# Tail of the last image: order of the closing matmuls, the final residual adds, and the queues of the last stores

A Trainium2 kernel in raw Bass, reviewed for correctness before it was run.

## The reference

~~~python
import numpy as np
import jax
import jax.numpy as jnp
def _softmax(x, axis=-1):
    return jax.nn.softmax(x, axis=axis)
def _gelu(x):
    return jax.nn.gelu(x, approximate=True)
def _silu(x):
    return jax.nn.silu(x)
def _sigmoid(x):
    return jax.nn.sigmoid(x)
def _layernorm(x, axis=-1, eps=1e-05):
    m = jnp.mean(x, axis=axis, keepdims=True)
    v = jnp.var(x, axis=axis, keepdims=True)
    return (x - m) / jnp.sqrt(v + eps)
def _scatter_add(tgt, idx, src, axis=0):
    return tgt.at[idx].add(src)
def _segment_sum(src, seg, n):
    return jax.ops.segment_sum(src, seg, n)
kernel_name = 'mk_conv_preact_d1_conv_nchw128_r4_928f8c'
def setup_inputs(seed: int=0):
    np.random.seed(seed)
    _w = jnp.asarray
    def _rec_inputs():
        import jax
        import jax.numpy as jnp
        _gk = jax.random.key(seed)
        x = -7.109e-05 + 0.9999 * jax.random.normal(jax.random.fold_in(_gk, 1), (8, 32, 64, 64), jnp.float32)
        return x
    x = _rec_inputs()
    def _L0_conv_setup():
        import jax, jax.numpy as jnp
        import numpy as np
        B, C, H, W = (8, 32, 64, 64)
        KERNELS = [1, 3, 5]
        def _dwconv(x, w, k):
            return jax.lax.conv_general_dilated(x, w, window_strides=(1, 1), padding=[(k // 2, k // 2), (k // 2, k // 2)], dimension_numbers=('NCHW', 'OIHW', 'NCHW'), feature_group_count=x.shape[1])
        key = jax.random.key(seed)
        ks = jax.random.split(key, 5)
        x = jax.random.normal(ks[0], (B, C, H, W), jnp.float32)
        w1 = jax.random.normal(ks[1], (4 * C, 1, 1, 1), jnp.float32) * 0.2
        w3 = jax.random.normal(ks[2], (4 * C, 1, 3, 3), jnp.float32) * 0.1
        w5 = jax.random.normal(ks[3], (4 * C, 1, 5, 5), jnp.float32) * 0.05
        w_proj = jax.random.normal(ks[4], (4 * C, 12 * C, 1, 1), jnp.float32) * 0.02
        return {'x': x, 'w1': w1, 'w3': w3, 'w5': w5, 'w_proj': w_proj}
    _L0_conv_all = _L0_conv_setup()
    _L0_conv_in = {k: v for k, v in _L0_conv_all.items() if k in ('w1', 'w3', 'w5', 'w_proj')}
    del _L0_conv_all
    return {'x': x, 'L0_conv_w1': _L0_conv_in['w1'], 'L0_conv_w3': _L0_conv_in['w3'], 'L0_conv_w5': _L0_conv_in['w5'], 'L0_conv_w_proj': _L0_conv_in['w_proj']}
def reference(x, L0_conv_w1, L0_conv_w3, L0_conv_w5, L0_conv_w_proj):
    import jax
    import jax.numpy as jnp
    def _L0_conv_ref(x, w1, w3, w5, w_proj):
        import jax, jax.numpy as jnp
        import numpy as np
        B, C, H, W = (8, 32, 64, 64)
        KERNELS = [1, 3, 5]
        def _dwconv(x, w, k):
            return jax.lax.conv_general_dilated(x, w, window_strides=(1, 1), padding=[(k // 2, k // 2), (k // 2, k // 2)], dimension_numbers=('NCHW', 'OIHW', 'NCHW'), feature_group_count=x.shape[1])
        xd = jnp.concatenate([x[:, :, 0::2, 0::2], x[:, :, 0::2, 1::2], x[:, :, 1::2, 0::2], x[:, :, 1::2, 1::2]], axis=1)
        feats = jnp.concatenate([_dwconv(xd, w1, 1), _dwconv(xd, w3, 3), _dwconv(xd, w5, 5)], axis=1)
        y = jnp.einsum('bchw,oc->bohw', feats, w_proj[:, :, 0, 0])
        c = y.shape[1] // 4
        ll, lh, hl, hh = jnp.split(y, 4, axis=1)
        out = jnp.zeros((y.shape[0], c, y.shape[2] * 2, y.shape[3] * 2), y.dtype)
        out = out.at[:, :, 0::2, 0::2].set(ll).at[:, :, 0::2, 1::2].set(lh).at[:, :, 1::2, 0::2].set(hl).at[:, :, 1::2, 1::2].set(hh)
        return out
    def _gn(v, G=32, eps=1e-05):
        B_, C_, H_, W_ = v.shape
        g = v.reshape(B_, G, C_ // G, H_, W_)
        m = jnp.mean(g, axis=(2, 3, 4), keepdims=True)
        s = jnp.var(g, axis=(2, 3, 4), keepdims=True)
        return ((g - m) / jnp.sqrt(s + eps)).reshape(v.shape)
    def _ln_c(v, eps=1e-06):
        m = jnp.mean(v, axis=1, keepdims=True)
        s = jnp.var(v, axis=1, keepdims=True)
        return (v - m) / jnp.sqrt(s + eps)
    def _ln_t(v, eps=1e-05):
        m = jnp.mean(v, axis=-1, keepdims=True)
        s = jnp.var(v, axis=-1, keepdims=True)
        return (v - m) / jnp.sqrt(s + eps)
    def _to_tokens(v):
        B_, C_, H_, W_ = v.shape
        return v.reshape(B_, C_, H_ * W_).transpose(0, 2, 1)
    def _from_tokens(t, like):
        B_, C_, H_, W_ = like.shape
        return t.transpose(0, 2, 1).reshape(B_, C_, H_, W_)
    x = x + _L0_conv_ref(_gn(x), L0_conv_w1, L0_conv_w3, L0_conv_w5, L0_conv_w_proj)
    return x
_drawn_inputs = setup_inputs
def setup_inputs(seed=0):
    import zlib
    import numpy as np
    out = dict(_drawn_inputs(seed))
    spreads = {}
    factors = {}
    for name, (base, spread) in spreads.items():
        noise = np.random.default_rng([zlib.crc32(name.encode()), seed]).standard_normal(out[name].shape)
        drawn = base * np.exp(spread * noise) if base else spread * noise
        out[name] = jnp.asarray(drawn.astype(out[name].dtype))
    for name, factor in factors.items():
        out[name] = (out[name] * factor).astype(out[name].dtype)
    return out
~~~

## The kernel before

This version passed the check below.

~~~python
from contextlib import ExitStack
import concourse.bass as bass
from concourse import mybir
ALU = mybir.AluOpType
ACT = mybir.ActivationFunctionType
F32 = mybir.dt.float32
F32R = mybir.dt.float32r
B, C, H, W = 8, 32, 64, 64
PH, PW = H // 2, W // 2
P = 4 * C
HALF = P // 2
PAIRS = B // 2
EPS = 1e-5
BANK_ROWS = 512 // PW
BANKS = PH // BANK_ROWS
PITCH = PW + 2
G_ROWS = PH + 4
G_SIZE = G_ROWS * PITCH + 4
S_SIZE = PH * PITCH + 4
INNER = [(0, 0)] + [(dy, dx) for dy in (-1, 0, 1) for dx in (-1, 0, 1) if (dy, dx) != (0, 0)]
RING = [(dy, dx) for dy in range(-2, 3) for dx in range(-2, 3) if max(abs(dy), abs(dx)) == 2]
EXTRA = [(1, 2), (-1, 2), (1, -2)]
EXTRA_OF = {0: EXTRA}
POOL_TAPS = [(0, 2), (-2, -2), (-2, 2), (2, -2), (2, 2), (-2, -1), (2, 1)]
POOL_N = [5, 5, 5, 6, 6, 6, 6, 6]
POOL_OF = [POOL_TAPS[:n] for n in POOL_N]
DVE_FIRST = (0, -2)
DVE_OF = [[DVE_FIRST] + [t for t in RING if t not in POOL_OF[b] + EXTRA_OF.get(b, []) + [DVE_FIRST]]
          for b in range(B)]
PE_TAPS = INNER + EXTRA
N_INNER, N_PE = len(INNER), len(PE_TAPS)
N_PROD = [len(taps) - 1 for taps in POOL_OF]
PROD_SIZE = max((PH - abs(dy)) * (PW - abs(dx)) for taps in POOL_OF for dy, dx in taps[1:])
LATE = (0, 1)
ADD_X_AT = [(4, 2), (6, 2), (7, 4)]
N_PADS = 7
PRODS = 10
TOP = BANK_ROWS + 1
WARM = (2, 2)
SUMS = 3
SLOTS = 4
def products_before(b):
    return sum(N_PROD[:b])
def steps_before(b):
    return sum(len(DVE_OF[n]) - 1 for n in range(b))
def w5_col(tap):
    return (tap[0] + 2) * 5 + tap[1] + 2
W3_AT, W1_AT = 25, 34
N_COEF = 35
def w3_col(tap):
    return W3_AT + (tap[0] + 1) * 3 + tap[1] + 1
def span(d, lo, hi):
    return max(lo, -d), min(hi, PH - d)
def build(nc, x, w1, w3, w5, wp, out):
    with ExitStack() as ctx:
        def sb(name, shape, dt):
            return ctx.enter_context(nc.sbuf_tensor(name, shape, dt))
        def ps(name, shape):
            return ctx.enter_context(nc.psum_tensor(name, shape, F32))
        def sem(name):
            return ctx.enter_context(nc.semaphore(name))
        X = sb("X", [P, PAIRS, PH, W], F32)
        Y = sb("Y", [P, 2, PH, PW, 2], F32)
        G = sb("G", [P, SLOTS, G_SIZE], F32)
        HI = sb("HI", [P, SLOTS, S_SIZE], F32R)
        LO = sb("LO", [P, SLOTS, S_SIZE], F32R)
        RING_SUM = sb("RING_SUM", [P, SUMS, PH, PW], F32)
        PROD = sb("PROD", [P, PRODS, PROD_SIZE], F32)
        F = sb("F", [P, 2, PH * PW], F32)
        wp_sb = sb("wp_sb", [P, 3 * P], F32)
        w_sb = sb("w_sb", [P, N_COEF], F32)
        coef = sb("coef", [P, N_COEF], F32)
        wpT = sb("wpT", [P, 3, P], F32)
        weff = sb("weff", [P, N_PE, P], F32)
        whi = sb("whi", [P, N_PE, P], F32R)
        wlo = sb("wlo", [P, N_PE, P], F32R)
        ident = sb("ident", [P, P], F32)
        ident_ph = sb("ident_ph", [P, P], F32)
        wp_ph = sb("wp_ph", [P, 3, P], F32)
        avg = sb("avg", [P, P], F32)
        mhalf = sb("mhalf", [P, PAIRS], F32)
        st = sb("st", [P, PAIRS, 4, 6], F32)
        agg = sb("agg", [P, PAIRS, 2], F32)
        dev = sb("dev", [P, PAIRS], F32)
        dev2 = sb("dev2", [P, PAIRS], F32)
        vare = sb("vare", [P, PAIRS], F32)
        rstd = sb("rstd", [P, PAIRS], F32)
        nbias = sb("nbias", [P, PAIRS], F32)
        YP = ps("YP", [P, 2, PH * PW])
        ACC = ps("ACC", [P, PH, PW])
        WT_PS = ps("WT_PS", [P, 512])
        SMALL = ps("SMALL", [P, 512])
        COEF_PS = SMALL[:, 0:N_COEF]
        COMB = [bank[:, 40:40 + 2 * PAIRS].rearrange("p (t s) -> p t s", s=2) for bank in (SMALL, SMALL, WT_PS, WT_PS)]
        x_loaded = [sem(f"x_loaded{t}") for t in range(PAIRS)]
        x_top = sem("x_top")
        wp_loaded, w_loaded = sem("wp_loaded"), sem("w_loaded")
        const_step, pads_zero = sem("const_step"), sem("pads_zero")
        permuted, g_top, hi_top = sem("permuted"), sem("g_top"), sem("hi_top")
        wt_ready, coef_ready = sem("wt_ready"), sem("coef_ready")
        wpT_ready, coef_copied = sem("wpT_ready"), sem("coef_copied")
        w5_scaled, weff_step = sem("w5_scaled"), sem("weff_step")
        whi_ready, wlo_ready, extra_ready = sem("whi_ready"), sem("wlo_ready"), sem("extra_ready")
        extra_low_ready = sem("extra_low_ready")
        bn_done, agg_done, comb_done = sem("bn_done"), sem("agg_done"), sem("comb_done")
        stat_step, rstd_done, stats_ready = sem("stat_step"), sem("rstd_done"), sem("stats_ready")
        stat_step_in = sem("stat_step_in")
        g_ready, hi_ready = sem("g_ready"), sem("hi_ready")
        neg_ready = sem("neg_ready")
        lo_ready = [sem(f"lo_ready{b}") for b in range(B)]
        first_prod, prod_ready, prod_added = sem("first_prod"), sem("prod_ready"), sem("prod_added")
        acc_step, late_done, f_ready = sem("acc_step"), sem("late_done"), sem("f_ready")
        last_bank = sem("last_bank")
        inner_done, conv_done, y_copied = sem("inner_done"), sem("conv_done"), sem("y_copied")
        half_added, last_added, stored = sem("half_added"), sem("last_added"), sem("stored")
        row_added = [sem(f"row_added{t}") for t in range(PAIRS - 1)]
        def image(tile, b, at, rows):
            size = rows * PITCH
            return tile[:, b % SLOTS, at:at + size].rearrange("p (r c) -> p r c", c=PITCH)
        def g_image(b, r0=0, r1=PH):
            return image(G, b, (2 + r0) * PITCH, r1 - r0)[:, :, 2:PITCH]
        def g_tap(b, tap, full=False):
            dy, dx = tap
            v = image(G, b, (2 + dy) * PITCH + 2 + dx, PH)[:, :, 0:PW]
            (r0, r1), (c0, c1) = ((0, PH), (0, PW)) if full else (span(dy, 0, PH), span(dx, 0, PW))
            return v[:, r0:r1, c0:c1]
        def part(tile, tap):
            (r0, r1), (c0, c1) = span(tap[0], 0, PH), span(tap[1], 0, PW)
            return tile[:, r0:r1, c0:c1]
        def prod(b, k):
            (r0, r1), (c0, c1) = span(POOL_OF[b][k + 1][0], 0, PH), span(POOL_OF[b][k + 1][1], 0, PW)
            return PROD[:, (products_before(b) + k) % PRODS, 0:(r1 - r0) * (c1 - c0)].rearrange("p (r c) -> p r c", c=c1 - c0)
        def s_image(tile, b, r0=0, r1=PH):
            return image(tile, b, r0 * PITCH, r1 - r0)[:, :, 2:PITCH]
        def of5(tap):
            return coef[:, w5_col(tap):w5_col(tap) + 1]
        block = ctx.enter_context(nc.Block())
        def load_x(eng, t, s, r0, r1):
            for par in range(2):
                for i in range(2):
                    p0 = HALF * par + C * i
                    src = x[2 * t + par].rearrange("c (h i) w -> i c h w", i=2)[i]
                    eng.dma_start(X[p0:p0 + C, t, r0:r1, :], src[:, r0:r1, :]).then_inc(s, 16)
        @block.sync
        def _(sp):
            load_x(sp, 0, x_top, 0, PH // 2)
            load_x(sp, 0, x_loaded[0], PH // 2, PH)
            for t in range(1, PAIRS):
                load_x(sp, t, x_loaded[t], 0, PH)
            def store(b, r0, r1):
                t, par = b // 2, b % 2
                for i in range(2):
                    p0 = HALF * par + C * i
                    dst = out[b].rearrange("c (h i) w -> i c h w", i=2)[i]
                    sp.dma_start(dst[:, r0:r1, :], X[p0:p0 + C, t, r0:r1, :]).then_inc(stored, 16)
            for t in range(PAIRS - 1):
                sp.wait_ge(row_added[t], 16)
                store(2 * t, 0, PH)
                store(2 * t + 1, 0, PH)
            for half in range(2):
                sp.wait_ge(half_added, half + 1)
                store(B - 2, half * BANK_ROWS, (half + 1) * BANK_ROWS)
            for half in range(2):
                sp.wait_ge(last_added, 2 * half + 2)
                store(B - 1, half * BANK_ROWS, (half + 1) * BANK_ROWS)
            sp.wait_ge(stored, 16 * (2 * B + 4))
        @block.gpsimd
        def _(pool):
            pool.memset(ident[:, :], 0.0).then_inc(const_step, 1)
            pool.memset(avg[:, :], 0.0).then_inc(const_step, 1)
            pool.wait_ge(const_step, 2)
            pool.affine_select(out=ident[:, :], in_=ident[:, :], compare_op=ALU.not_equal, fill=1.0,
                               base=0, pattern=[[-1, P]], channel_multiplier=1).then_inc(const_step, 1)
            pool.affine_select(out=avg[:, :], in_=avg[:, :], compare_op=ALU.not_equal, fill=0.5,
                               base=0, pattern=[[-1, P]], channel_multiplier=1).then_inc(const_step, 1)
            a = avg[:, :].rearrange("p (b i c) -> p b i c", b=2, i=2)
            for i in range(2):
                pool.wait_ge(const_step, 4 + i)
                pool.affine_select(out=a[:, :, i, :], in_=a[:, :, i, :], compare_op=ALU.not_equal, fill=0.5,
                                   base=-C * (1 - i), pattern=[[-HALF, 2], [-1, C]],
                                   channel_multiplier=1).then_inc(const_step, 1)
            pool.memset(mhalf[:, :], -0.5).then_inc(const_step, 1)
            for tile in (HI, LO):
                v = tile[:, :, 0:PH * PITCH].rearrange("p b (r c) -> p b r c", c=PITCH)
                pool.memset(v[:, :, :, 0:2].bitcast(F32), 0.0).then_inc(pads_zero, 1)
                pool.memset(tile[:, :, PH * PITCH:S_SIZE].bitcast(F32), 0.0).then_inc(pads_zero, 1)
            v = G[:, :, 0:G_ROWS * PITCH].rearrange("p b (r c) -> p b r c", c=PITCH)
            pool.memset(v[:, :, 2:PH + 2, 0:2], 0.0).then_inc(pads_zero, 1)
            pool.memset(G[:, :, 0:2 * PITCH], 0.0).then_inc(pads_zero, 1)
            pool.memset(G[:, :, (PH + 2) * PITCH:G_SIZE], 0.0).then_inc(pads_zero, 1)
            def inv_std(n, a, b):
                pool.wait_ge(const_step, 7)
                pool.wait_ge(stat_step, n)
                pool.tensor_tensor(rstd[:, a:b], vare[:, a:b], mhalf[:, a:b], ALU.pow).then_inc(rstd_done, 1)
            def sum_ring(b):
                pool.wait_ge(hi_ready, b + 1)
                if b == 0:
                    pool.tensor_tensor(s_image(LO, b), g_image(b), s_image(HI, b).bitcast(F32),
                                       ALU.subtract).then_inc(lo_ready[0], 1)
                else:
                    pool.wait_ge(pads_zero, N_PADS)
                    pool.wait_ge(neg_ready, b)
                    at, size = 2 * PITCH + 2, PH * PITCH - 2
                    pool.dma_start(LO[:, b % SLOTS, 2:2 + size], G[:, b % SLOTS, at:at + size],
                                   accum_op=ALU.add).then_inc(lo_ready[b], 16)
                pool.wait_ge(first_prod, b + 1)
                for k in range(N_PROD[b]):
                    pool.wait_ge(prod_ready, products_before(b) + k + 1)
                    if k > 0:
                        pool.wait_ge(prod_added, products_before(b) + k)
                    dst = part(RING_SUM[:, b % SUMS, :, :], POOL_OF[b][k + 1])
                    pool.tensor_tensor(dst, dst, prod(b, k), ALU.add).then_inc(prod_added, 1)
                    if (b, k) in ADD_X_AT:
                        add_x(ADD_X_AT.index((b, k)))
            def add_x(t):
                pool.wait_ge(y_copied, 4 * (t + 1))
                pool.dma_start(X[:, t, :, :].rearrange("p h w -> p (h w)"),
                               Y[:, t % 2, :, :, :].rearrange("p h w j -> p (h w j)"),
                               accum_op=ALU.add).then_inc(row_added[t], 16)
            inv_std(1, 0, 1)
            pool.wait_ge(extra_ready, 1)
            pool.tensor_tensor(wlo[:, N_INNER:N_PE, :], weff[:, N_INNER:N_PE, :],
                               whi[:, N_INNER:N_PE, :].bitcast(F32), ALU.subtract).then_inc(extra_low_ready, 1)
            pool.wait_ge(whi_ready, 1)
            pool.tensor_tensor(wlo[:, 0:N_INNER, :], weff[:, 0:N_INNER, :],
                               whi[:, 0:N_INNER, :].bitcast(F32), ALU.subtract).then_inc(wlo_ready, 1)
            sum_ring(0)
            inv_std(2, 1, 2)
            for b in range(1, B):
                sum_ring(b)
                if b == 1:
                    inv_std(3, 2, PAIRS)
            pool.wait_ge(y_copied, 2 * (B - 1))
            for half in range(2):
                rows = slice(half * BANK_ROWS, (half + 1) * BANK_ROWS)
                xr = X[0:HALF, PAIRS - 1, rows, :].rearrange("p h w -> p (h w)")
                yr = Y[0:HALF, (PAIRS - 1) % 2, rows, :, :].rearrange("p h w j -> p (h w j)")
                pool.tensor_tensor(xr, xr, yr, ALU.add).then_inc(half_added, 1)
        @block.scalar
        def _(act):
            act.dma_start(wp_sb[:, :], wp.rearrange("o c a b -> o (c a b)")).then_inc(wp_loaded, 16)
            act.dma_start(w_sb[:, 0:W3_AT], w5.rearrange("c a h w -> c (a h w)")).then_inc(w_loaded, 16)
            act.dma_start(w_sb[:, W3_AT:W1_AT], w3.rearrange("c a h w -> c (a h w)")).then_inc(w_loaded, 16)
            act.dma_start(w_sb[:, W1_AT:N_COEF], w1.rearrange("c a h w -> c (a h w)")).then_inc(w_loaded, 16)
            act.wait_ge(wt_ready, 1)
            for k in range(3):
                act.activation(wpT[:, k, :].rearrange("p (j i o) -> p j i o", j=2, i=2),
                               WT_PS[:, k * P:(k + 1) * P].rearrange("p (i j o) -> p j i o", j=2, i=2),
                               ACT.Copy).then_inc(wpT_ready, 1)
            act.wait_ge(wpT_ready, 3)
            act.wait_ge(coef_copied, 1)
            def scale_w5(n0, n1):
                for n in range(n0, n1):
                    act.activation(weff[:, n, :], wpT[:, 2, :], ACT.Copy,
                                   scale=of5(PE_TAPS[n])).then_inc(w5_scaled, 1)
            scale_w5(0, N_PE)
            act.wait_ge(w5_scaled, N_PE)
            act.activation(whi[:, N_INNER:N_PE, :], weff[:, N_INNER:N_PE, :], ACT.Copy).then_inc(extra_ready, 1)
            def normalise(b, r0, r1, done):
                if b >= SLOTS:
                    act.wait_ge(f_ready, b - SLOTS + 1)
                    act.wait_ge(lo_ready[b - SLOTS], 16 if b > SLOTS else 1)
                t, p0 = b // 2, HALF * (b % 2)
                rows = X[p0:p0 + HALF, t, r0:r1, :].rearrange("p h (w j) -> p h w j", j=2)
                for j in range(2):
                    act.activation(g_image(b, r0, r1)[HALF * j:HALF * (j + 1)], rows[:, :, :, j], ACT.Identity,
                                   bias=nbias[p0:p0 + HALF, t:t + 1],
                                   scale=rstd[p0:p0 + HALF, t:t + 1]).then_inc(done, 1)
            def split(b):
                act.wait_ge(g_ready, 2 * b + 2)
                if b >= SLOTS:
                    act.wait_ge(inner_done, b - SLOTS + 1)
                act.activation(s_image(HI, b), g_image(b), ACT.Copy).then_inc(hi_ready, 1)
                act.wait_ge(hi_ready, b + 1)
                act.activation(s_image(LO, b), s_image(HI, b).bitcast(F32), ACT.Copy,
                               scale=-1.0).then_inc(neg_ready, 1)
            def products(b):
                if b - SUMS in LATE:
                    act.wait_ge(f_ready, b - SUMS + 1)
                elif b > SUMS:
                    act.wait_ge(acc_step, steps_before(b - SUMS) + 1)
                act.activation(RING_SUM[:, b % SUMS, :, :], g_tap(b, POOL_OF[b][0], True), ACT.Copy,
                               scale=of5(POOL_OF[b][0])).then_inc(first_prod, 1)
                for k in range(N_PROD[b]):
                    if products_before(b) + k >= PRODS:
                        act.wait_ge(prod_added, products_before(b) + k - PRODS + 1)
                    act.activation(prod(b, k), g_tap(b, POOL_OF[b][k + 1]), ACT.Copy,
                                   scale=of5(POOL_OF[b][k + 1])).then_inc(prod_ready, 1)
            def copy_y(b):
                act.wait_ge(conv_done, b + 1)
                if b >= 4:
                    act.wait_ge(row_added[b // 2 - 2], 16)
                p0 = HALF * (b % 2)
                for j in range(2):
                    act.activation(Y[p0:p0 + HALF, b // 2 % 2, :, :, j],
                                   YP[HALF * j:HALF * (j + 1), b % 2, :].rearrange("p (h w) -> p h w", w=PW),
                                   ACT.Copy).then_inc(y_copied, 1)
            act.wait_ge(pads_zero, N_PADS)
            act.wait_ge(stats_ready, 1)
            normalise(0, 0, TOP, g_top)
            act.wait_ge(g_top, 2)
            act.activation(s_image(HI, 0, 0, TOP), g_image(0, 0, TOP), ACT.Copy).then_inc(hi_top, 1)
            normalise(0, TOP, PH, g_ready)
            act.wait_ge(g_ready, 2)
            act.activation(s_image(HI, 0, TOP, PH), g_image(0, TOP, PH), ACT.Copy).then_inc(hi_ready, 1)
            products(0)
            for b in range(1, B):
                if b >= 3:
                    copy_y(b - 3)
                if b in (2, 4):
                    act.wait_ge(stats_ready, b // 2 + 1)
                normalise(b, 0, PH, g_ready)
                split(b)
                products(b)
            copy_y(B - 3)
            copy_y(B - 2)
        @block.vector
        def _(dve):
            def permute(dst, src):
                dve.tensor_copy(dst.rearrange("p (j i c) -> p j i c", j=2, i=2),
                                src.rearrange("p (i j c) -> p j i c", i=2, j=2)).then_inc(permuted, 1)
            dve.wait_ge(const_step, 4)
            permute(ident_ph[:, :], ident[:, :])
            dve.wait_ge(wp_loaded, 16)
            for k in range(3):
                permute(wp_ph[:, k, :], wp_sb[:, k * P:(k + 1) * P])
            dve.wait_ge(coef_ready, 1)
            dve.tensor_copy(coef[:, :], COEF_PS).then_inc(coef_copied, 1)
            def bn(t, q0=0, q1=4):
                for q in range(q0, q1):
                    if t == 0 and q == 0:
                        dve.wait_ge(x_top, 64)
                    elif t == 0 and q == 2 or q == 0:
                        dve.wait_ge(x_loaded[t], 64)
                    rows = X[:, t, q * PH // 4:(q + 1) * PH // 4, :].rearrange("p h w -> p (h w)")
                    dve.bn_stats(st[:, t, q, :], rows).then_inc(bn_done, 1)
            def aggregate(t):
                dve.wait_ge(bn_done, 4 * t + 4)
                dve.bn_aggr(agg[:, t, :], st[:, t, :, :].rearrange("p q s -> p (q s)")).then_inc(agg_done, 1)
            def variance(n, a, b):
                dve.wait_ge(comb_done, n)
                dve.tensor_tensor(dev[:, a:b], agg[:, a:b, 0], COMB[a][:, a:b, 0], ALU.subtract).then_inc(stat_step_in, 1)
                dve.wait_ge(stat_step_in, 2 * n - 1)
                dve.tensor_tensor(dev2[:, a:b], dev[:, a:b], dev[:, a:b], ALU.mult).then_inc(stat_step_in, 1)
                dve.wait_ge(stat_step_in, 2 * n)
                dve.scalar_tensor_tensor(vare[:, a:b], dev2[:, a:b], EPS, COMB[a][:, a:b, 1],
                                         ALU.add, ALU.add).then_inc(stat_step, 1)
            def bias(n, a, b):
                dve.wait_ge(rstd_done, n)
                dve.scalar_tensor_tensor(nbias[:, a:b], COMB[a][:, a:b, 0], -1.0, rstd[:, a:b],
                                         ALU.mult, ALU.mult).then_inc(stats_ready, 1)
            def add_w3(*taps):
                for n in taps:
                    dve.wait_ge(w5_scaled, n + 1)
                    dve.scalar_tensor_tensor(weff[:, n, :], wpT[:, 1, :], coef[:, w3_col(INNER[n]):w3_col(INNER[n]) + 1],
                                             weff[:, n, :], ALU.mult, ALU.add).then_inc(weff_step, 1)
            dve.wait_ge(wpT_ready, 3)
            dve.wait_ge(coef_copied, 1)
            bn(0, 0, 2)
            add_w3(0, 1, 2)
            bn(0, 2, 4)
            aggregate(0)
            add_w3(3, 4)
            variance(1, 0, 1)
            add_w3(5, 6)
            bias(1, 0, 1)
            add_w3(7, 8)
            dve.scalar_tensor_tensor(weff[:, 0, :], wpT[:, 0, :], coef[:, W1_AT:W1_AT + 1],
                                     weff[:, 0, :], ALU.mult, ALU.add).then_inc(weff_step, 1)
            dve.wait_ge(weff_step, N_INNER + 1)
            dve.tensor_copy(whi[:, 0:N_INNER, :], weff[:, 0:N_INNER, :]).then_inc(whi_ready, 1)
            bn(1)
            def add_tap(b, k):
                tap, last = DVE_OF[b][k], len(DVE_OF[b]) - 1
                steps, f_image = steps_before(b), F[:, b % 2, :].rearrange("p (h w) -> p h w", w=PW)
                if k > 0:
                    dve.wait_ge(acc_step, steps + k)
                if k == 0 and b in LATE:
                    if b > 0:
                        dve.wait_ge(f_ready, b)
                    dve.wait_ge(g_ready, 2 * b + 2)
                    dve.tensor_scalar(ACC[:, :, :], g_tap(b, tap, True), of5(tap), None,
                                      ALU.mult).then_inc(acc_step, 1)
                elif k == 0:
                    dve.wait_ge(f_ready, b)
                    dve.wait_ge(prod_added, products_before(b + 1))
                    dve.scalar_tensor_tensor(ACC[:, :, :], g_tap(b, tap, True), of5(tap), RING_SUM[:, b % SUMS, :, :],
                                             ALU.mult, ALU.add).then_inc(acc_step, 1)
                elif k < last:
                    dve.scalar_tensor_tensor(part(ACC, tap), g_tap(b, tap), of5(tap), part(ACC, tap),
                                             ALU.mult, ALU.add).then_inc(acc_step, 1)
                elif b in LATE:
                    dve.scalar_tensor_tensor(part(ACC, tap), g_tap(b, tap), of5(tap), part(ACC, tap),
                                             ALU.mult, ALU.add).then_inc(late_done, 1)
                    dve.wait_ge(late_done, LATE.index(b) + 1)
                    if b >= 2:
                        dve.wait_ge(conv_done, b - 1)
                    dve.wait_ge(prod_added, products_before(b + 1))
                    dve.tensor_tensor(f_image, ACC[:, :, :], RING_SUM[:, b % SUMS, :, :], ALU.add).then_inc(f_ready, 1)
                else:
                    if b >= 2:
                        dve.wait_ge(conv_done, b - 1)
                    dve.scalar_tensor_tensor(f_image, g_tap(b, tap, True), of5(tap), ACC[:, :, :],
                                             ALU.mult, ALU.add).then_inc(f_ready, 1)
            between = {(0, 0): lambda: aggregate(1), (0, 2): lambda: (bn(2), aggregate(2)), (0, 3): lambda: variance(2, 1, 2),
                       (0, 4): lambda: bn(3), (0, 6): lambda: aggregate(3), (0, 5): lambda: bias(2, 1, 2),
                       (0, 7): lambda: variance(3, 2, PAIRS), (1, 5): lambda: bias(3, 2, PAIRS)}
            for b in range(B):
                for k in range(len(DVE_OF[b])):
                    add_tap(b, k)
                    if (b, k) in between:
                        between[b, k]()
            for half in range(2):
                dve.wait_ge(last_bank, half + 1)
                r0 = half * BANK_ROWS
                for j in range(2):
                    xr = X[HALF:P, PAIRS - 1, r0:r0 + BANK_ROWS, :].rearrange("p h (w j) -> p h w j", j=2)[:, :, :, j]
                    yr = YP[HALF * j:HALF * (j + 1), 1, r0 * PW:(r0 + BANK_ROWS) * PW].rearrange("p (h w) -> p h w", w=PW)
                    dve.tensor_tensor(xr, yr, xr, ALU.add).then_inc(last_added, 1)
        @block.tensor
        def _(pe):
            pe.wait_ge(const_step, 4)
            for k in range(3):
                pe.wait_ge(permuted, k + 2)
                mm = nc.tensor.transpose(WT_PS[:, k * P:(k + 1) * P], wp_ph[:, k, :], ident[:, :])
            mm.then_inc(wt_ready, 1)
            pe.wait_ge(w_loaded, 48)
            nc.tensor.matmul(COEF_PS, ident_ph[:, :], w_sb[:, :],
                             start=True, stop=True).then_inc(coef_ready, 1)
            def combine(n, a, b):
                pe.wait_ge(const_step, 6)
                pe.wait_ge(agg_done, b)
                nc.tensor.matmul(COMB[a][:, a:b, :].rearrange("p t s -> p (t s)"), avg[:, :],
                                 agg[:, a:b, :].rearrange("p t s -> p (t s)"),
                                 start=True, stop=True).then_inc(comb_done, 1)
            def tap_matmuls(b, n, w, tile, start=False, banks=range(BANKS)):
                dy, dx = PE_TAPS[n]
                c0, c1 = (0, PW) if abs(dx) < 2 else span(dx, 0, PW)
                for bank in banks:
                    r0, r1 = span(dy, bank * BANK_ROWS, (bank + 1) * BANK_ROWS)
                    src = image(tile, b, (r0 + dy) * PITCH + 2 + dx, r1 - r0)[:, :, c0:c1]
                    dst = YP[:, b % 2, r0 * PW:r1 * PW].rearrange("p (r c) -> p r c", c=PW)[:, :, c0:c1]
                    mm = nc.tensor.matmul(dst, w[:, n, :], src, start=start, stop=False, skip_group_check=True)
                return mm
            def high(b):
                if b == 0:
                    for bank, rows_ready in enumerate([hi_top, hi_ready]):
                        pe.wait_ge(rows_ready, 1)
                        for n in range(N_INNER):
                            tap_matmuls(b, n, whi, HI, start=(n == 0), banks=[bank])
                    combine(2, 1, 2)
                    pe.wait_ge(wlo_ready, 1)
                else:
                    pe.wait_ge(hi_ready, b + 1)
                    if b >= 2:
                        pe.wait_ge(y_copied, 2 * (b - 1))
                    for n in range(N_INNER):
                        tap_matmuls(b, n, whi, HI, start=(n == 0))
                if b == 1:
                    combine(3, 2, PAIRS)
                for n in range(N_INNER):
                    tap_matmuls(b, n, wlo, HI)
            def low(b):
                pe.wait_ge(lo_ready[b], 16 if b > 0 else 1)
                for n in range(N_INNER):
                    mm = tap_matmuls(b, n, whi, LO)
                extra = EXTRA_OF.get(b, [])
                if extra:
                    pe.wait_ge(extra_low_ready, 1)
                for tap in extra:
                    n = PE_TAPS.index(tap)
                    tap_matmuls(b, n, whi, HI)
                    tap_matmuls(b, n, wlo, HI)
                    mm = tap_matmuls(b, n, whi, LO)
                mm.then_inc(inner_done, 1)
            def ring(b):
                pe.wait_ge(f_ready, b + 1)
                for bank in range(BANKS):
                    cols = slice(bank * 512, (bank + 1) * 512)
                    mm = nc.tensor.matmul(YP[:, b % 2, cols], wpT[:, 2, :], F[:, b % 2, cols],
                                          start=False, stop=True, skip_group_check=True)
                    if b == B - 1:
                        mm.then_inc(last_bank, 1)
                if b < B - 1:
                    mm.then_inc(conv_done, 1)
            def keep_warm():
                nc.tensor.matmul(YP[:, 0, 0:3 * P], ident[:, :], wp_ph[:, :, :].rearrange("p k o -> p (k o)"),
                                 start=True, stop=True)
            for _ in range(WARM[0]):
                keep_warm()
            combine(1, 0, 1)
            for _ in range(WARM[1]):
                keep_warm()
            pe.wait_ge(whi_ready, 1)
            for b in range(B):
                high(b)
                if b > 0:
                    ring(b - 1)
                low(b)
            ring(B - 1)
_INS = ["x", "L0_conv_w1", "L0_conv_w3", "L0_conv_w5", "L0_conv_w_proj"]
def kernel(**inputs):
    import numpy as _np
    import concourse.bacc as _bacc
    from concourse import mybir as _mybir
    from concourse.bass_utils import run_bass_kernel_spmd as _run
    nc = _bacc.Bacc("TRN2", target_bir_lowering=False, num_devices=1)
    arrays, args = {}, []
    for name in _INS:
        a = _np.ascontiguousarray(inputs[name])
        arrays[f"in_{name}_dram"] = a
        args.append(nc.dram_tensor(f"in_{name}_dram", a.shape, _mybir.dt.from_np(a.dtype), kind="ExternalInput").ap())
    args.append(nc.dram_tensor("out_dram", (B, C, H, W), F32, kind="ExternalOutput").ap())
    build(nc, *args)
    r = _run(nc, [arrays], core_ids=[0])
    return r.results[0]["out_dram"]
~~~

## The change

The change shortens the tail after the last image. Three low-part taps for the lower half of image 7 are held back, so the upper half can receive its ring matmul and be released to the Vector engine's residual add sooner. The held taps and the second ring matmul then run while that add is in progress. The last two stores are issued from two queues, SP and Activation, so that their issue times overlap.

~~~diff
--- before.py
+++ after.py
@@ -38,8 +38,10 @@
 TOP = BANK_ROWS + 1
 WARM = (2, 2)
 SUMS = 3
 SLOTS = 4
+LAST_ROWS = [(0, BANK_ROWS), (BANK_ROWS, PH)]
+HELD = 3
 def products_before(b):
     return sum(N_PROD[:b])
 def steps_before(b):
     return sum(len(DVE_OF[n]) - 1 for n in range(b))
@@ -109,9 +111,9 @@
         neg_ready = sem("neg_ready")
         lo_ready = [sem(f"lo_ready{b}") for b in range(B)]
         first_prod, prod_ready, prod_added = sem("first_prod"), sem("prod_ready"), sem("prod_added")
         acc_step, late_done, f_ready = sem("acc_step"), sem("late_done"), sem("f_ready")
-        last_bank = sem("last_bank")
+        last_rows = sem("last_rows")
         inner_done, conv_done, y_copied = sem("inner_done"), sem("conv_done"), sem("y_copied")
         half_added, last_added, stored = sem("half_added"), sem("last_added"), sem("stored")
         row_added = [sem(f"row_added{t}") for t in range(PAIRS - 1)]
         def image(tile, b, at, rows):
@@ -140,30 +142,32 @@
                 for i in range(2):
                     p0 = HALF * par + C * i
                     src = x[2 * t + par].rearrange("c (h i) w -> i c h w", i=2)[i]
                     eng.dma_start(X[p0:p0 + C, t, r0:r1, :], src[:, r0:r1, :]).then_inc(s, 16)
+        def store_rows(eng, b, i, r0, r1):
+            p0 = HALF * (b % 2) + C * i
+            dst = out[b].rearrange("c (h i) w -> i c h w", i=2)[i]
+            eng.dma_start(dst[:, r0:r1, :], X[p0:p0 + C, b // 2, r0:r1, :]).then_inc(stored, 16)
         @block.sync
         def _(sp):
             load_x(sp, 0, x_top, 0, PH // 2)
             load_x(sp, 0, x_loaded[0], PH // 2, PH)
             for t in range(1, PAIRS):
                 load_x(sp, t, x_loaded[t], 0, PH)
             def store(b, r0, r1):
-                t, par = b // 2, b % 2
                 for i in range(2):
-                    p0 = HALF * par + C * i
-                    dst = out[b].rearrange("c (h i) w -> i c h w", i=2)[i]
-                    sp.dma_start(dst[:, r0:r1, :], X[p0:p0 + C, t, r0:r1, :]).then_inc(stored, 16)
+                    store_rows(sp, b, i, r0, r1)
             for t in range(PAIRS - 1):
                 sp.wait_ge(row_added[t], 16)
                 store(2 * t, 0, PH)
                 store(2 * t + 1, 0, PH)
             for half in range(2):
                 sp.wait_ge(half_added, half + 1)
                 store(B - 2, half * BANK_ROWS, (half + 1) * BANK_ROWS)
-            for half in range(2):
-                sp.wait_ge(last_added, 2 * half + 2)
-                store(B - 1, half * BANK_ROWS, (half + 1) * BANK_ROWS)
+            for n, (r0, r1) in enumerate(LAST_ROWS):
+                sp.wait_ge(last_added, 2 * n + 2)
+                for i in range(2 if n == 0 else 1):
+                    store_rows(sp, B - 1, i, r0, r1)
             sp.wait_ge(stored, 16 * (2 * B + 4))
         @block.gpsimd
         def _(pool):
             pool.memset(ident[:, :], 0.0).then_inc(const_step, 1)
@@ -313,8 +317,11 @@
                 split(b)
                 products(b)
             copy_y(B - 3)
             copy_y(B - 2)
+            for n, (r0, r1) in enumerate(LAST_ROWS[1:]):
+                act.wait_ge(last_added, 2 * n + 4)
+                store_rows(act, B - 1, 1, r0, r1)
         @block.vector
         def _(dve):
             def permute(dst, src):
                 dve.tensor_copy(dst.rearrange("p (j i c) -> p j i c", j=2, i=2),
@@ -409,14 +416,13 @@
                 for k in range(len(DVE_OF[b])):
                     add_tap(b, k)
                     if (b, k) in between:
                         between[b, k]()
-            for half in range(2):
-                dve.wait_ge(last_bank, half + 1)
-                r0 = half * BANK_ROWS
+            for n, (r0, r1) in enumerate(LAST_ROWS):
+                dve.wait_ge(last_rows, n + 1)
                 for j in range(2):
-                    xr = X[HALF:P, PAIRS - 1, r0:r0 + BANK_ROWS, :].rearrange("p h (w j) -> p h w j", j=2)[:, :, :, j]
-                    yr = YP[HALF * j:HALF * (j + 1), 1, r0 * PW:(r0 + BANK_ROWS) * PW].rearrange("p (h w) -> p h w", w=PW)
+                    xr = X[HALF:P, PAIRS - 1, r0:r1, :].rearrange("p h (w j) -> p h w j", j=2)[:, :, :, j]
+                    yr = YP[HALF * j:HALF * (j + 1), 1, r0 * PW:r1 * PW].rearrange("p (h w) -> p h w", w=PW)
                     dve.tensor_tensor(xr, yr, xr, ALU.add).then_inc(last_added, 1)
         @block.tensor
         def _(pe):
             pe.wait_ge(const_step, 4)
@@ -461,10 +467,11 @@
                 for n in range(N_INNER):
                     tap_matmuls(b, n, wlo, HI)
             def low(b):
                 pe.wait_ge(lo_ready[b], 16 if b > 0 else 1)
+                held = HELD if b == B - 1 else 0
                 for n in range(N_INNER):
-                    mm = tap_matmuls(b, n, whi, LO)
+                    mm = tap_matmuls(b, n, whi, LO, banks=range(BANKS) if n < N_INNER - held else [0])
                 extra = EXTRA_OF.get(b, [])
                 if extra:
                     pe.wait_ge(extra_low_ready, 1)
                 for tap in extra:
@@ -474,16 +481,22 @@
                     mm = tap_matmuls(b, n, whi, LO)
                 mm.then_inc(inner_done, 1)
             def ring(b):
                 pe.wait_ge(f_ready, b + 1)
+                if b == B - 1:
+                    for n, (r0, r1) in enumerate(LAST_ROWS):
+                        if n == 1:
+                            for tap in range(N_INNER - HELD, N_INNER):
+                                tap_matmuls(b, tap, whi, LO, banks=[1])
+                        cols = slice(r0 * PW, r1 * PW)
+                        nc.tensor.matmul(YP[:, b % 2, cols], wpT[:, 2, :], F[:, b % 2, cols],
+                                         start=False, stop=True, skip_group_check=True).then_inc(last_rows, 1)
+                    return
                 for bank in range(BANKS):
                     cols = slice(bank * 512, (bank + 1) * 512)
                     mm = nc.tensor.matmul(YP[:, b % 2, cols], wpT[:, 2, :], F[:, b % 2, cols],
                                           start=False, stop=True, skip_group_check=True)
-                    if b == B - 1:
-                        mm.then_inc(last_bank, 1)
-                if b < B - 1:
-                    mm.then_inc(conv_done, 1)
+                mm.then_inc(conv_done, 1)
             def keep_warm():
                 nc.tensor.matmul(YP[:, 0, 0:3 * P], ident[:, :], wp_ph[:, :, :].rearrange("p k o -> p (k o)"),
                                  start=True, stop=True)
             for _ in range(WARM[0]):
~~~

## The check

The check is the build for the chip, then a run in the instruction-level simulator with its race detector on. The run must end, and the outputs must be finite and agree with the reference within bounds. The ways it can end:

A. it passes
B. a data race: two accesses to the same memory (SBUF, PSUM or DRAM) that nothing orders, a PSUM bank conflict among them
C. a semaphore race: a wait that different increments can meet, or an increment or clear that is not ordered with a wait and can change what the wait sees
D. deadlock or hang: instructions wait on each other for ever, whether the build finds the cycle, the simulator stops, or the run times out
E. NaN or inf turns up in an output or on the way
F. wrong values: finite, but they differ from the reference by more than the check allows
G. a read of memory that was never written or still holds another tile's data, or an access out of bounds
H. the build refuses the kernel: no space, an operand or instruction that the hardware rules do not allow, or a check of the builder such as low-precision accumulation
I. the chip stops the program with an error

## The review, before the run

**PSUM accumulation for image 7 (`YP[:, 1]`).** `N_INNER` is 9 and `HELD` is 3. `low(7)` therefore runs taps 0–5 on both banks and taps 6–8 with `[0]` only. `ring(7)` then runs `range(6, 9)` with `banks=[1]`. Every (tap, bank) pair appears exactly once.

Bank 0 has all its taps before its ring matmul, and bank 1 has its held taps before its own. The order of additions within each bank is the same as before, so the numbers should not move. All added matmuls use `start=False` and `skip_group_check=True`. The only clears remain those of `high(7)` at `n == 0`.

**Bank conflict, PE against DVE.** After `last_rows` reaches 1, DVE reads columns 0–511 of `YP[:, 1]` while PE writes the held taps. For bank 1, `span` gives r0 = 16 and r1 = 32, or 31 for dy = 1. The destination stays in columns 512–1023, a separate 2 KiB bank. `YP` takes four whole banks and is the first PSUM tensor, so the halves align with banks. The earlier version already overlapped a bank 1 ring matmul with the bank 0 read.

**`last_rows`.** It has two increments, each attached to the ring matmul that closes its half. DVE waits for 1 and then 2. PE matmuls finish in program order, so each increment covers the earlier taps.

**`LO` slot 3 read late.** `inner_done` for image 7 now fires before the held taps read `LO`. The only reader of that semaphore is `act.wait_ge(inner_done, b - SLOTS + 1)`, whose largest value is 4, at b = 7. The eighth increment frees nothing, and no later image writes slot 3. The wait `pe.wait_ge(lo_ready[b], 16 if b > 0 else 1)` precedes the held taps in program order.

**`conv_done`.** `ring` returns early for b = 7, so there are still seven increments. `copy_y(6)` waits for 7, and DVE waits for at most 6.

**`last_added`.** DVE makes four increments in order. SP waits for 2 and 4. ACT waits for `2 * n + 4` with n = 0, which is 4 and belongs to rows 16–32. Writing `2 * n + 2` there would have been wrong, because the slice `LAST_ROWS[1:]` restarts the index.

**Stores of image 7.** SP stores rows 0–16 for i = 0 and 1, then rows 16–32 for i = 0. ACT stores rows 16–32 for i = 1, from partitions 96–127. No piece is missing or doubled. The ACT store reads `X` only after both lower-half adds.

**`stored`: the place that deserves the least trust.** Its increments now come from two DMA queues. The count is 12 for the first three pairs, 4 for image 6, 3 from SP and 1 from ACT: 20 stores, or 320. SP waits for `16 * (2 * B + 4)` = 320. That is the full total, so no subset of increments can meet it, whatever order the queues finish in. No other wait uses `stored`, and the ACT store is covered before the end of the kernel.

**DRAM writes from two queues.** The SP and ACT stores interleave rows of `out[7]` by parity i, through `"c (h i) w -> i c h w"`. The bytes are disjoint. Only a detector that compared bounding ranges would object.

**Deadlock.** ACT's new wait comes after `copy_y(B - 2)`, its last work that others need apart from the store behind that wait, which only SP's final wait on `stored` needs. DVE's final adds need only PE's `ring(7)`, which needs `f_ready` at 8. No cycle runs through ACT.

**Python and shapes.** `store_rows` is defined in the scope of `build` before both blocks use it. `tap_matmuls` receives an index as its second argument, as its signature expects. Slices are 512 columns wide, within one bank. No `last_bank` reference remains. No new dtype or operand form appears, and a plain DMA from ACT is already used for the weights.

Chances: A 91%, B 2%, C 3%, D 1%, E 0.5%, F 1%, G 0.5%, H 0.8%, I 0.2%.

Forecast: A.

## The result

The version passed the check.

## An earlier try

An earlier version of this change failed with a data race:

~~~text
PsumBankConflict: PSUM bank conflict (core 0): DVE READ(YP) and the earlier PE WRITE(YP) both use PSUM bank 3, partitions 0-31, and nothing orders them: the earlier instruction is PE instruction #478 and engine DVE is only synchronized with PE instructions through #477. Two engines may not access one 2048-byte PSUM bank within the same 32-partition quadrant at the same time, reads included and whether or not their bytes overlap (here partitions 0-127 on PE and 0-63 on DVE): the bank is one single-ported RAM per partition and the hardware does not arbitrate. On trn2 the NEFF runs to completion and NRT reports TRAINIUM_NC_ERROR_TYPE_PSUM_COLLISION (NRT_EXEC_COMPLETED_WITH_ERR, code 1004), a colliding read can return corrupted data and a colliding Activation or DVE write is mostly dropped; measured for every pairing of a PE write, an Activation read or write and a DVE read or write in one block, clean across quadrants and across banks. Order the two with a semaphore wait, or put them on different banks. (neuron-cc's scheduler fences such pairs, in a pass concourse does not run; Tile serializes the accesses to each PSUM bank.)
[cut]
~~~

From that version to this one:

~~~diff
--- before.py
+++ after.py
@@ -39,7 +39,7 @@
 WARM = (2, 2)
 SUMS = 3
 SLOTS = 4
-LAST_ROWS = [(0, BANK_ROWS), (BANK_ROWS, 3 * BANK_ROWS // 2), (3 * BANK_ROWS // 2, PH)]
+LAST_ROWS = [(0, BANK_ROWS), (BANK_ROWS, PH)]
 HELD = 3
 def products_before(b):
     return sum(N_PROD[:b])
@@ -167,7 +167,7 @@
                 sp.wait_ge(last_added, 2 * n + 2)
                 for i in range(2 if n == 0 else 1):
                     store_rows(sp, B - 1, i, r0, r1)
-            sp.wait_ge(stored, 16 * (2 * B + 6))
+            sp.wait_ge(stored, 16 * (2 * B + 4))
         @block.gpsimd
         def _(pool):
             pool.memset(ident[:, :], 0.0).then_inc(const_step, 1)
~~~

## Which parts matter

Each of these was run through the same check:

- the change without its part at lines 151 to 165 (from `t, par = b // 2, b % 2`) of the kernel before: failed with a data race ("RaceCondition: Single-core race (core 0) / WRITE(out_dram) without proper synchronization with prior op WRITE(out_dram) that updates stored to 320, but this WRITE only waited on stored >= 0. Both are SDMA packets (numbered per (queue, engine) ring, over the whole run, in the order their producers registered them): prior is packets on HWDGE queue of Activation (qActDynamicHW) engines 0,1,2,3,4,5,6,7,8,9,10,11,12,13,14,15 (#4 on engine 0); current is packets on HWDGE queue of SP (qSPDynamicHW) engines 0,1,2,3,4,5,6,7,8,9,10,11,12,13,14,15 (#39 on engine 0)")

## Why

The riskiest place is the overlap of PE and DVE on `YP[:, 1]` at the end. `YP` holds `2 * PH * PW` = 2048 fp32 words per partition, which is four banks. Image 7 uses the second half of it, so its rows 0–15 lie in the third bank and rows 16–31 in the fourth.

`LAST_ROWS = [(0, BANK_ROWS), (BANK_ROWS, PH)]` cuts exactly at that bank edge. The first ring matmul increments `last_rows`, and `dve.wait_ge(last_rows, n + 1)` lets DVE read the third bank. PE then runs the held taps with `banks=[1]` and the second ring matmul, all in the fourth bank. DVE enters the fourth bank only after `last_rows` is 2, which the last PE write into it raises.

The earlier try shows how narrow this is. It had three pieces, and the second and third, rows 16–24 and 24–32, shared the fourth bank. After the second increment DVE was free to read that bank, and nothing ordered the read against the third ring matmul's write to it. The tool named "PSUM bank 3" and said that DVE was ordered only through the PE instruction before the conflicting one, which fits this reading. The bytes of the two pieces were disjoint, and that did not help. The Trainium skill, page "PSUM — Partial Sum Buffer", states the rule by bank and 32-partition quadrant, not by address. The repair merged the two pieces and lowered the `stored` target from 22 to 20 transfers. Nothing else changed.

The second place is the division of the last stores between SP and ACT. SP's `for i in range(2 if n == 0 else 1)` leaves out i = 1 of the lower half, and ACT's `store_rows(act, B - 1, 1, r0, r1)` writes exactly that piece. The run without lines 151 to 165 put back SP's old loop and kept ACT's store. By the code, the odd output rows of the lower half of image 7 were then written twice. The check reported an unordered `WRITE(out_dram)` on the Activation queue against one on the SP queue. In the full version the two queues write rows of different parity in that lower half, and the detector raised nothing.

With the pieces divided, the count closes. There are 12 stores for the first three pairs, 4 for image 6, 3 by SP and 1 by ACT, which makes 20. `sp.wait_ge(stored, 16 * (2 * B + 4))` is 320, the full total, so it also covers the ACT store. ACT's `act.wait_ge(last_added, 2 * n + 4)` is 4 for its only trip, after both lower-half adds. A value of 2 would let the store read `X` before those adds (not run).

The sums are kept by the split of taps. `low(7)` runs taps 6–8 on bank 0 only, and `ring(7)` runs the same three on bank 1 before that bank's ring matmul. Leaving them out of either place would lose terms, and repeating them would add terms twice (not run).

`inner_done` for image 7 now comes before the held reads of `LO`. That is harmless, since the largest value waited for is 4 and no later image takes that slot.

The evidence does not isolate `HELD`, the ACT wait or the early `return` in `ring`. Nothing shown says whether the tail became shorter.

## On a chip

The pass does not show that the second queue saves time: the Trainium skill, page "DMA: Bandwidth & Descriptors", says that SP and ACT transfers run on the same 16 DMA engines and that a second issuer saves only the sequencer's issue time. The bank split follows the collision rule of the PSUM page, but no chip run is shown.

## The review in hindsight

The forecast was right. The deciding step was to work out where the held taps land: "The destination stays in columns 512–1023, a separate 2 KiB bank", together with "the halves align with banks". The alignment of the released pieces with banks is what the earlier try lacked.

The note that no piece of the store is "missing or doubled" was the other one that mattered, since the run with SP's old loop failed on a doubled piece. The doubt about a detector that compares bounding ranges is closed by the pass.

Two small points remain. The review's `span` figures, r1 = 32, or 31 for dy = 1, are right in general; the held taps 6, 7 and 8 are (1, -1), (1, 0) and (1, 1), so r1 is 31 for all three. The review also put the least trust in the count of `stored`, while the runs that failed did so over a PSUM bank shared by two pieces and an output piece stored twice.

## What to carry to other kernels

When a PSUM result is released in pieces to another engine while PE goes on writing, check that every cut along the columns falls on a 2 KiB bank edge; disjoint columns of one bank can still collide within a 32-partition quadrant. When stores move from one queue to another, list every piece with its issuer and check that each is written once, because without a semaphore wait the two queues are not ordered with each other. Then recount the final semaphore total over both queues.
